# A change to a kernel

A Trainium2 kernel in Tile. Each change is traced through the code before it is run; then its result is given, and at the end why.

## The inputs

From the reference program:

~~~python
kernel_name = 'mk_cond_seq_d2_seqx_r4_d72e26'
~~~

The reference program's inputs, by name, type and shape:

~~~text
x: float32 [32, 256, 256]
cond_2048: float32 [32, 512]
mask_BxS_ff1: float32 [32, 256]
mask_BxS_ik0: int32 [32, 256]
L0_cond_norm_w: float32 [256]
L0_cond_norm_b: float32 [256]
L0_cond_q_w: float32 [256, 256]
L0_cond_q_b: float32 [256]
L0_cond_k_w: float32 [256, 256]
L0_cond_k_b: float32 [256]
L0_cond_v_w: float32 [256, 256]
L0_cond_v_b: float32 [256]
L0_cond_emb_w: float32 [512, 512]
L0_cond_emb_b: float32 [512]
L0_cond_sb_norm_w: float32 [256]
L0_cond_sb_norm_b: float32 [256]
L0_cond_out_w: float32 [256, 256]
L0_cond_out_b: float32 [256]
L1_cond_norm_scale: float32 [256]
L1_cond_norm_bias: float32 [256]
L1_cond_Wq: float32 [256, 256]
L1_cond_bq: float32 [256]
L1_cond_Wk: float32 [256, 256]
L1_cond_bk: float32 [256]
L1_cond_Wv: float32 [256, 256]
L1_cond_bv: float32 [256]
L1_cond_film_emb_W: float32 [512, 512]
L1_cond_film_emb_b: float32 [512]
L1_cond_film_norm_scale: float32 [256]
L1_cond_film_norm_bias: float32 [256]
L1_cond_film_out_W: float32 [256, 256]
L1_cond_film_out_b: float32 [256]
~~~

## The kernel

This version passes the check below. Parts that the changes do not touch are left out, as marked.

~~~python
from contextlib import ExitStack
import concourse.bass as bass
import concourse.tile as tile
from concourse import mybir
from concourse.masks import make_identity
from concourse._compat import with_exitstack
F32 = mybir.dt.float32
F32R = mybir.dt.float32r
I32 = mybir.dt.int32
AF = mybir.ActivationFunctionType
ALU = mybir.AluOpType
AX = mybir.AxisListType
PSUM = bass.MemoryType.PSUM
P = 128
T = 256
D = 256
H = 16
TE = 512
# ... lines 19 to 49 stand in the diff
    return ap.bitcast(F32)
@with_exitstack
def tile_cond_seq(ctx: ExitStack, tc: tile.TileContext, a: dict, out: bass.AP):
# ... lines 53 to 221 stand in the diff
        nc.vector.tensor_tensor(
            keep1.rearrange("p (b c) -> p c b", c=2),
            kpT.rearrange("p (c b) -> p c b", c=2),
# ... lines 225 to 231 stand in the diff
        for j, t in enumerate(tiles):
            st = gp.tile([P, 6], F32, tag="st", name=f"st_{nm}_{j}", bufs=4)
            nc.vector.bn_stats(st, t)
            nc.vector.bn_aggr(mv[:, j, :], st)
        v = gp.tile([P, n], F32, tag=f"lv{n}", name=f"lv_{nm}")
        nc.vector.tensor_scalar(v, mv[:, :, 1], EPS, None, ALU.add)
        ti = gp.tile([P, n], I32, tag=f"li{n}", name=f"li_{nm}")
        nc.vector.tensor_scalar(ti, v.bitcast(I32), 1, None, ALU.logical_shift_right)
        y0 = gp.tile([P, n], I32, tag=f"ly{n}", name=f"ly_{nm}")
        nc.vector.tensor_scalar(y0, ti, -1.0, RSQRT_SEED, ALU.mult, ALU.add)
        cur = y0.bitcast(F32)
        for it, cf in enumerate((1.0, 0.25, 0.0625)):
            ya = gp.tile([P, n], F32, tag=f"la{n}", name=f"la_{nm}_{it}")
            yb = gp.tile([P, n], F32, tag=f"lb{n}", name=f"lb_{nm}_{it}")
            yc = gp.tile([P, n], F32, tag=f"lc{n}", name=f"lc_{nm}_{it}")
            nc.vector.tensor_tensor(ya, cur, cur, ALU.mult)
            nc.vector.scalar_tensor_tensor(yb, ya, cf, v, ALU.mult, ALU.mult)
            nc.vector.scalar_tensor_tensor(yc, yb, 3.0, cur, ALU.subtract, ALU.mult)
            cur = yc
        sc = gp.tile([P, n, 2], F32, tag=f"sc{n}", name=f"sc_{nm}", bufs=3)
        nc.vector.tensor_scalar(sc[:, :, 0], cur, -0.125, None, ALU.mult)
        nc.vector.scalar_tensor_tensor(sc[:, :, 1], cur, 0.125, mv[:, :, 0], ALU.mult, ALU.mult)
        return sc
    def normalize(dst, src, sc, j):
        nc.gpsimd.tensor_scalar(dst, src, sc[:, j, 0:1], sc[:, j, 1:2], ALU.mult, ALU.add)
# ... lines 257 to 263 left out
    def split(src, tag, nm, bufs):
        hi = gp.tile([P, 2, 256], F32R, tag=tag + "h", name=f"{tag}h_{nm}", bufs=bufs)
        lo = gp.tile([P, 2, 256], F32R, tag=tag + "l", name=f"{tag}l_{nm}", bufs=bufs)
        if TM["sp"] == 0:
            nc.gpsimd.tensor_scalar(hi, src, 1.0, 0.0, ALU.mult, ALU.add)
        elif TM["sp"] == 1:
            nc.scalar.copy(hi, src)
        else:
            nc.vector.tensor_copy(hi, src)
        nc.gpsimd.tensor_tensor(lo, src, f32(hi), ALU.subtract)
        return hi, lo
    def ln_split(nm, src, sc, j0, xh=None):
        if xh is None:
            xh = gp.tile([P, 2, 256], F32, tag="x", name=f"xh_{nm}", bufs=3)
        for c in range(2):
            normalize(xh[:, c, :], src[:, c, :], sc, j0 + c)
        return xh
    def transpose_split(nm, xh):
        pt = psg(f"xt_{nm}")
        for dc in range(2):
            for c in range(2):
                nc.tensor.transpose(pt[:, dc, c * P : (c + 1) * P], xh[:, c, dc * P : (dc + 1) * P], ident)
        th = gp.tile([P, 2, 256], F32R, tag="th", name=f"th_{nm}", bufs=3)
        tl = gp.tile([P, 2, 256], F32R, tag="tl", name=f"tl_{nm}", bufs=3)
# ... lines 288 to 315 stand in the diff
                nc.sync.dma_start(f32(KS[sl])[r : r + 2, :, :], mdram[bi, 0:2, :].unsqueeze(1).to_broadcast([2, 8, 256]))
        def trans():
            s = bt[bi]
            s["th"], s["tl"] = transpose_split(f"a{bi}", s["n"])
            s["qk"] = gp.tile([P, 2, 2, 512], F32R, tag="qk", name=f"qk_{bi}", bufs=1)
        def qk(j, fc):
            s = bt[bi]
            w = "qk"[j] + "0"
            bias = (bq0, bk0)[j][:, fc : fc + 1]
            if fc == 0:
                s["pqk"] = psg(f"pj_{j}_{bi}")
            pt = s["pqk"][:, fc, :]
            fs = slice(fc * P, (fc + 1) * P)
            mm3(
                pt,
                [wh[w][:, dc, fs] for dc in range(2)],
                [wl[w][:, dc, fs] for dc in range(2)],
                [s["th"][:, dc, :] for dc in range(2)],
                [s["tl"][:, dc, :] for dc in range(2)],
# ... lines 335 to 337 left out
            ns = slice(fc * 256, (fc + 1) * 256)
            nc.scalar.activation(s["qk"][:, j, 0, ns], pt, AF.Identity, bias=bias)
            nc.vector.scalar_tensor_tensor(s["qk"][:, j, 1, ns], pt, bias, f32(s["qk"])[:, j, 0, ns], ALU.add, ALU.subtract)
        def spill(j):
            s = bt[bi]
            if j == 0:
                s["dr"] = dram.tile([2, 2, 16, 8, 512], F32, tag="dr", name=f"dr_{bi}", bufs=3)
            nc.sync.dma_start(s["dr"][j].rearrange("hl d j m -> (d j) hl m"), f32(s["qk"])[:, j, :, :])
        def spread(j):
            s = bt[bi]
            dst = f32((QS, KS)[j][sl])
# ... lines 349 to 354 left out
        def vproj():
            s = bt[bi]
            pt = psg(f"pv_{bi}")
            for c in range(2):
# ... lines 359 to 369 left out
                nc.scalar.activation(
# ... lines 371 to 373 left out
                    scale=mask0[:, 2 * bi + c : 2 * bi + c + 1],
# ... lines 375 to 395 left out
    def stage_max(bi, t0):
# ... lines 397 to 404 left out
        def nmax():
# ... lines 406 to 409 left out
            nc.vector.scalar_tensor_tensor(nh[:, :, 1, :], mx, -1.0, f32(nh)[:, :, 0, :], ALU.mult, ALU.subtract)
            pt = psg(f"nmt_{bi}")
            for c in range(2):
                nc.tensor.transpose(pt.bitcast(F32R)[0:32, 0, c * P : (c + 1) * P], nh[:, c, :, :].rearrange("p a b -> p (a b)"), identr)
            nt = gp.tile([32, 256], F32R, tag="nt", name=f"nt_{bi}")
            nc.scalar.copy(nt, pt[0:32, 0, :])
            nd = dram.tile([2, 2, 8, 256], F32, tag="nd", name=f"nd_{bi}", bufs=3)
            nc.sync.dma_start(nd.rearrange("hl par j n -> (hl par j) n"), f32(nt))
            for par in range(2):
                r = par * 64 + 50
                nc.sync.dma_start(f32(QS[sl])[r : r + 2, :, :], nd[:, par, :, :])
        for i in range(8):
            at(t0 + i / 8, smax, i // 4, i % 4)
        at(t0 + 1, nmax)
    def stage_att(bi, t0):
        sl = bi % 3
        def stexp(c, g):
            s = bt[bi]
            sp_ = ps_s.tile([P, 2, 2, 256], F32, tag="s", name=f"t_{bi}_{c}_{g}")
            scores(sp_, KS[sl], QS[sl], c, 52, g)
            e = gp.tile([P, 2, 2, 256], F32, tag="e", name=f"e_{bi}_{c}_{g}", bufs=3)
            nc.scalar.activation(e, sp_, AF.Exp)
            s[f"e{c}_{g}"] = e
        def av(g):
            s = bt[bi]
            if g == 0:
                s["yT"] = gp.tile([P, 4, 256], F32, tag="yT", name=f"yT_{bi}", bufs=1)
            for c in range(2):
                e = s[f"e{c}_{g}"]
                for jj in range(2):
                    for par in range(2):
                        h4 = 2 * jj + par
                        nc.tensor.matmul(
                            PAV[h4 * 32 : h4 * 32 + 17, g % 2, :],
                            VA[sl][:, c, 4 * g + h4, :],
                            e[:, par, jj, :],
                            start=(c == 0),
                            stop=(c == 1),
                            tile_position=(0, h4 * 32),
                        )
            if g % 2 == 1:
                nc.scalar.copy(s["yT"][:, g - 1 : g + 1, :], PAV)
# ... lines 452 to 460 stand in the diff
                for g in range(4):
                    nc.tensor.transpose(pt[:, g, :, :].rearrange("p h d -> p (h d)"), yT[:, g, c * P : (c + 1) * P], ident)
                rs = gp.tile([P, 4, 4, 1], F32, tag="rs", name=f"rs_{bi}_{c}")
                nc.vector.reciprocal(rs, pt[:, :, :, 16:17])
                nc.vector.tensor_tensor(
                    st[p][f"y{b}"][:, c, :].rearrange("p (g h d) -> p (g h) d", g=4, h=4),
                    pt[:, :, :, 0:16].rearrange("p g h d -> p (g h) d"),
                    rs.rearrange("p g h o -> p (g h) o").to_broadcast([P, 16, 16]),
                    ALU.mult,
                )
        for g in range(4):
            for c in range(2):
# ... lines 473 to 482 stand in the diff
            for c in range(2):
                normalize(yh[:, c, :], s[f"{ykey}{b}"][:, c, :], s["fsc"], 2 * b + c)
        def silu(b):
# ... lines 486 to 492 stand in the diff
                for c in range(2):
                    nc.tensor.transpose(pt[:, fc, c * P : (c + 1) * P], yh[:, c, fc * P : (fc + 1) * P], ident)
                A, Bs = FA[l][:, fc, bi : bi + 1], FB[l][:, fc, bi : bi + 1]
                nc.scalar.activation(t_[:, fc, :], pt[:, fc, :], AF.Tanh, bias=Bs, scale=A)
                nc.scalar.activation(h[:, fc, :], pt[:, fc, :], AF.Identity, bias=Bs, scale=A)
            nc.vector.scalar_tensor_tensor(h, t_, 1.0, h, ALU.add, ALU.mult)
            s[f"s{l}{b}"] = split(h, "s", f"{l}_{p}_{b}", 2)
        def proj(b):
            s = st[p]
            sh, sl = s[f"s{l}{b}"]
            pt = psg(f"po{l}_{p}_{b}")
            w = f"o{l}"
            for c in range(2):
                ts_ = slice(c * P, (c + 1) * P)
                mm3(
                    pt[:, c, :],
                    [sh[:, fc, ts_] for fc in range(2)],
                    [sl[:, fc, ts_] for fc in range(2)],
                    [wh[w][:, fc, :] for fc in range(2)],
                    [wl[w][:, fc, :] for fc in range(2)],
                    True,
                    True,
                )
# ... lines 516 to 543 stand in the diff
        def kproj(b):
            s = st[p]
            s[f"kE{b}"] = gp.tile([P, 2, 256], F32, tag="kE", name=f"kE_{p}_{b}", bufs=1)
            pt = psg(f"pk1_{p}_{b}")
            for fc in range(2):
                fs = slice(fc * P, (fc + 1) * P)
                mm3(
                    pt[:, fc, :],
                    [wh["k1"][:, dc, fs] for dc in range(2)],
                    [wl["k1"][:, dc, fs] for dc in range(2)],
                    [s[f"th{b}"][:, dc, :] for dc in range(2)],
                    [s[f"tl{b}"][:, dc, :] for dc in range(2)],
# ... lines 556 to 558 left out
                nc.tensor.matmul(pt[:, fc, :], krow[:, fs], KR[p % 2][:, b * 256 : (b + 1) * 256], start=False, stop=True)
# ... lines 560 to 562 left out
            nc.vector.tensor_scalar(nm, mx, -1.0, None, ALU.mult)
            ks = gp.tile([P, 2], F32, tag="kks", name=f"kks_{p}_{b}")
            kr = gp.tile([P, 2], F32, tag="kkr", name=f"kkr_{p}_{b}")
            for fc in range(2):
                nc.scalar.activation(s[f"kE{b}"][:, fc, :], pt[:, fc, :], AF.Exp, bias=nm[:, fc : fc + 1], accum_out=ks[:, fc : fc + 1])
            nc.vector.reciprocal(kr, ks)
            for fc in range(2):
                nc.gpsimd.tensor_scalar(s[f"kE{b}"][:, fc, :], s[f"kE{b}"][:, fc, :], kr[:, fc : fc + 1], 0.0, ALU.mult, ALU.add)
        def vproj(b):
            s = st[p]
            v1 = s[f"v1{b}"] = gp.tile([P, 2, 2, 128], F32, tag="v1", name=f"v1_{p}_{b}", bufs=1)
            pt = psg(f"pv1_{p}_{b}")
            for c in range(2):
                ts_ = slice(c * P, (c + 1) * P)
                mm3(
                    pt[:, c, :],
                    [s[f"th{b}"][:, dc, ts_] for dc in range(2)],
                    [s[f"tl{b}"][:, dc, ts_] for dc in range(2)],
                    [wh["v1"][:, dc, :] for dc in range(2)],
                    [wl["v1"][:, dc, :] for dc in range(2)],
                    True,
# ... lines 584 to 590 stand in the diff
                    AF.Copy,
                    scale=keep1[:, kc : kc + 1],
                )
        def ktrans(b):
            s = st[p]
            kt = s[f"kt{b}"] = gp.tile([P, 2, 256], F32, tag="kt", name=f"kt_{p}_{b}", bufs=1)
            pt = psg(f"ktp_{p}_{b}")
            for c in range(2):
                for fc in range(2):
                    nc.tensor.transpose(pt[:, c, fc * P : (fc + 1) * P], s[f"kE{b}"][:, fc, c * P : (c + 1) * P], ident)
            nc.scalar.copy(kt, pt)
# ... lines 602 to 608 stand in the diff
                    nc.tensor.matmul(pt[:, fc, 0:128], s[f"v1{b}"][:, c, fc, :], kt[:, c, fc * P : (fc + 1) * P], start=(c == 0), stop=(c == 1))
            nc.vector.tensor_tensor(ab[:, :, 0:128], pt[:, :, 0:128], bmask.unsqueeze(1).to_broadcast([P, 2, P]), ALU.mult)
        def qproj(b):
            s = st[p]
            pt = psg(f"pq1_{p}_{b}")
            for c in range(2):
                ts_ = slice(c * P, (c + 1) * P)
                mm3(
                    pt[:, c, :],
                    [s[f"th{b}"][:, dc, ts_] for dc in range(2)],
                    [s[f"tl{b}"][:, dc, ts_] for dc in range(2)],
                    [wh["q1"][:, dc, :] for dc in range(2)],
                    [wl["q1"][:, dc, :] for dc in range(2)],
# ... lines 622 to 625 left out
            nc.vector.tensor_tensor(qs, pt, bq1.unsqueeze(1).to_broadcast([P, 2, 256]), ALU.add)
# ... lines 627 to 629 left out
            nc.vector.tensor_tensor(q4, q4, qm.unsqueeze(2).to_broadcast([P, 32, 16]), ALU.subtract)
            qe = s[f"qe{b}"] = gp.tile([P, 2, 256], F32, tag="qe", name=f"qe_{p}_{b}", bufs=1)
            nc.scalar.activation(qe.rearrange("p c f -> p (c f)"), qs.rearrange("p c f -> p (c f)"), AF.Exp)
        def qtrans(b):
            s = st[p]
            qe = s[f"qe{b}"]
            qt = s[f"qt{b}"] = gp.tile([P, 2, 256], F32, tag="qt", name=f"qt_{p}_{b}", bufs=1)
            pt = psg(f"qtp_{p}_{b}")
            for fc in range(2):
                for c in range(2):
                    nc.tensor.transpose(pt[:, fc, c * P : (c + 1) * P], qe[:, c, fc * P : (fc + 1) * P], ident)
            nc.scalar.copy(qt, pt)
# ... lines 642 to 649 stand in the diff
                    nc.tensor.matmul(pt[:, fc, 0:136], qt[:, fc, c * P : (c + 1) * P], ab[:, fc, :], start=True, stop=True)
                rs = gp.tile([P, 2, 8], F32, tag="rs1", name=f"rs1_{p}_{b}_{c}")
                nc.vector.reciprocal(rs, pt[:, :, 128:136])
                nc.vector.tensor_tensor(
                    s[f"z{b}"][:, c, :].rearrange("p (a h d) -> p a h d", a=2, d=16),
                    pt[:, :, 0:128].rearrange("p a (h d) -> p a h d", d=16),
                    rs.unsqueeze(3).to_broadcast([P, 2, 8, 16]),
                    ALU.mult,
# ... lines 658 to 681 stand in the diff
        stage_att(b, b + TM["att"])
    for _, _, f, args in sorted(todo, key=lambda e: e[:2]):
        f(*args)
_OUT_SHAPE = (32, 256, 256)
def _arrays(i):
    import numpy as np
    def c(v, *idx):
        v = np.asarray(v)
        for ax, ix in enumerate(idx):
            if ix is not None:
                v = np.take(v, ix, axis=ax)
        return np.ascontiguousarray(v)
    f = np.arange(256)
    fc, r = f // 128, f % 128
    qp = fc * 128 + (r % 8) * 16 + r // 8
    hv, d = f // 16, f % 16
    g, jj, par = hv // 4, (hv // 2) % 2, hv % 2
    vp = (jj * 8 + 2 * g + par) * 16 + d
    vp2 = np.concatenate([vp, vp + 256])
    a = {
        "x": c(i["x"]),
# ... lines 703 to 738 stand in the diff
    import numpy as _np
    import concourse.bacc as _bacc
    import concourse.tile as _tile
    from concourse import mybir as _mybir
    from concourse.bass_utils import run_bass_kernel_spmd as _run
    nc = _bacc.Bacc("TRN2", target_bir_lowering=False, num_devices=1)
    arrays, args = {}, {}
    for name, arr in _arrays(inputs).items():
        arrays[f"in_{name}_dram"] = arr
        args[name] = nc.dram_tensor(f"in_{name}_dram", arr.shape, _mybir.dt.from_np(arr.dtype), kind="ExternalInput").ap()
    out = nc.dram_tensor("out_0_dram", _OUT_SHAPE, _mybir.dt.from_np(_np.dtype("float32")), kind="ExternalOutput").ap()
    with _tile.TileContext(nc) as tc:
        tile_cond_seq(tc, args, out)
    r = _run(nc, [arrays], core_ids=[0])
    return r.results[0]["out_0_dram"]
~~~

## The check

Each version is built for the chip and then run in the instruction-level simulator with its race detector on. The run must end, and the outputs must be finite and agree with the reference within bounds. A version can fail by a data race, a semaphore race, a deadlock, NaN or inf, wrong values, a read of memory that it has not written, or a refusal by the build. The simulator fills memory that was never written with NaN and refuses most reads of bytes that still belong to an earlier tile. Tile gives a tile its slot at its first write; tiles of one tag take their slots in the order in which the code first writes them, while other ready work may be reordered; a deadlock over slots is found when the kernel is built. The race detector takes semaphore waits and drains, with what follows from them, as order. Queue order serves between TensorE's matmuls and transposes, except in the row-tile case below; on another engine it does not order a compute instruction's write after an earlier compute instruction's read, whatever the distance. It also counts as data races, when nothing orders them, two engines on one PSUM bank and 32-partition quadrant, reads included; two matmuls from different row tiles of one tiling mode into one bank and quadrant; and two Pool instructions in which different Q7 cores both read or both write the same 16 partitions, the cores being counted from each operand's start partition. A wait on an engine's compute instruction covers its earlier compute instructions. Most reads of SBUF or PSUM bytes last written under another tensor's name are refused, padding included.

## Change 1, to the kernel above

~~~diff
--- before.py
+++ after.py
@@ -19,31 +19,40 @@
 EPS = 1e-5
 NEG = -1.0e30
 RSQRT_SEED = float(0x5F3759DF)
-WNAMES = ["q0", "k0", "v0", "o0", "q1", "k1", "v1", "o1"]
+WNAMES = ["q0", "k0", "v0", "q1", "k1", "v1", "o0", "o1"]
 TM = {
-    "ld": -1.5,
+    "ld": -1.35,
     "stats": 0.7,
     "split": -0.5,
-    "trans": 0.0,
-    "qk": 0.1,
+    "trans": 0.06,
+    "qk": 0.116,
     "spread": 0.6,
-    "v": 0.7,
-    "max": 1.2,
+    "v": 0.88,
+    "max": 1.18,
     "att": 2.5,
-    "av": 0.12,
-    "y": 0.2,
-    "c": 3.8,
+    "av": 0.14,
+    "y": 0.18,
+    "c": 3.938,
     "res": -1.0,
     "fs": 0.05,
     "fb": 0.3,
-    "ft": 0.1,
-    "fp": 0.3,
-    "n1": 0.1,
-    "l1": 0.7,
-    "l1b": 0.5,
-    "l1s": 0.08,
-    "f1": 0.1,
+    "ft0": 0.15,
+    "fp0": 0.83,
+    "ft1": 0.15,
+    "fp1": 0.83,
+    "l1": 1.23,
+    "l1b": 0.745,
+    "tr": 0.7,
+    "kp": 0.75,
+    "vp": 0.80,
+    "kt": 0.85,
+    "qp": 0.90,
+    "at": 0.95,
+    "qt": 1.0,
+    "y1": 1.05,
+    "f1": 3.2,
     "sp": 1,
+    "tail": 2,
 }
 VNAMES = ["nw0", "nb0", "qb0", "kb0", "sw0", "sb0", "nw1", "nb1", "sw1", "sb1", "e0s", "e0b", "e1s", "e1b"]
 def f32(ap):
@@ -53,169 +62,198 @@
     nc = tc.nc
     x_in = a["x"]
     B = x_in.shape[0]
-    NP = B // 2
     const = ctx.enter_context(tc.tile_pool(name="const", bufs=1))
     ps_s = ctx.enter_context(tc.tile_pool(name="ps_s", bufs=2, space=PSUM))
     ps_av = ctx.enter_context(tc.tile_pool(name="ps_av", bufs=1, space=PSUM))
     ps_g = ctx.enter_context(tc.tile_pool(name="ps_g", bufs=3, space=PSUM))
     def psg(name):
         return ps_g.tile([P, 2, 256], F32, tag="g", name=name)
+    gp = ctx.enter_context(tc.tile_pool(name="gp", bufs=2))
+    st = {}
+    bt = {}
+    todo = []
+    def at(t, f, *args):
+        todo.append((t, len(todo), f, args))
     ident = const.tile([P, P], F32, name="ident")
     make_identity(nc, ident)
+    ones_r = const.tile([2, P], F32R, name="ones_r")
+    sel01 = const.tile([P, 1], F32, name="sel01")
+    nident1 = const.tile([P, 1], F32, name="nident1")
     identr = const.tile([P, P], F32R, name="identr")
-    nc.vector.tensor_copy(identr, ident)
-    ones_r = const.tile([P, P], F32R, name="ones_r")
-    nc.vector.memset(f32(ones_r), 1.0)
-    sel01 = const.tile([P, 1], F32, name="sel01")
-    nc.vector.tensor_tensor(sel01, ident[:, 0:1], ident[:, 1:2], ALU.add)
-    nident1 = const.tile([P, 1], F32, name="nident1")
-    nc.vector.tensor_scalar(nident1, ident[:, 1:2], -1.0, None, ALU.mult)
     QS = [const.tile([P, 8, 256], F32R, name=f"QS{i}") for i in range(3)]
     KS = [const.tile([P, 8, 256], F32R, name=f"KS{i}") for i in range(3)]
     VA = [const.tile([P, 2, H, 17], F32, name=f"VA{i}") for i in range(3)]
     KR = [const.tile([3, 512], F32R, name=f"KR{i}") for i in range(2)]
-    for i in range(3):
-        nc.gpsimd.memset(f32(QS[i]), 1.0)
-        nc.gpsimd.memset(f32(KS[i]), 1.0)
-        nc.gpsimd.memset(VA[i], 1.0)
-    for i in range(2):
-        nc.vector.memset(f32(KR[i]), 1.0)
     PAV = ps_av.tile([P, 2, 256], F32, name="PAV")
-    nc.vector.memset(PAV, 0.0)
     bmask = const.tile([P, P], F32, name="bmask")
     hsel = const.tile([P, 8], F32, name="hsel")
-    nc.gpsimd.memset(hsel, 1.0)
-    nc.gpsimd.affine_select(out=hsel, in_=hsel, pattern=[[-16, 8]], compare_op=ALU.is_ge, fill=0.0, base=0, channel_multiplier=1)
-    nc.gpsimd.affine_select(out=hsel, in_=hsel, pattern=[[16, 8]], compare_op=ALU.is_ge, fill=0.0, base=15, channel_multiplier=-1)
-    nc.vector.tensor_copy(bmask.rearrange("p (a b) -> p a b", b=16), hsel.unsqueeze(2).to_broadcast([P, 8, 16]))
     ABD = [const.tile([P, 2, 136], F32, name=f"ABD{i}") for i in range(2)]
-    for i in range(2):
-        for c in range(2):
-            nc.vector.tensor_copy(ABD[i][:, c, 128:136], hsel)
     wh, wl = {}, {}
+    for nm in WNAMES:
+        wh[nm] = const.tile([P, 2, 256], F32R, name=f"wh_{nm}")
+        wl[nm] = const.tile([P, 2, 256], F32R, name=f"wl_{nm}")
     bq0 = const.tile([P, 2], F32, name="bq0")
     bk0 = const.tile([P, 2], F32, name="bk0")
     vrow = [const.tile([2, 256], F32R, name=f"vrow{i}") for i in range(2)]
     krow = const.tile([3, 256], F32R, name="krow")
     bq1 = const.tile([P, 256], F32, name="bq1")
-    ob = [const.tile([P, 256], F32, name=f"ob{i}") for i in range(2)]
+    ob = const.tile([P, 2, 256], F32, name="ob")
     FA = [const.tile([P, 2, B], F32, name=f"FA{i}") for i in range(2)]
     FB = [const.tile([P, 2, B], F32, name=f"FB{i}") for i in range(2)]
     mask0 = const.tile([P, 2 * B], F32, name="mask0")
     keep1 = const.tile([P, 2 * B], F32, name="keep1")
+    vT = const.tile([P, len(VNAMES), 2], F32, name="vT")
+    vv = {v: vT[:, j, :] for j, v in enumerate(VNAMES)}
     dram = ctx.enter_context(tc.tile_pool(name="dram", bufs=2, space=bass.MemoryType.DRAM))
     mdram = dram.tile([B, 3, 256], F32, name="mdram", bufs=1)
-    for i in range(2):
-        nc.sync.dma_start(ob[i], a[f"ob{i}"].unsqueeze(0).to_broadcast([P, 256]))
-    with tc.tile_pool(name="setup", bufs=2) as sp:
-        vecs = sp.tile([2 * len(VNAMES), P], F32, name="vecs", bufs=1)
-        for j, v in enumerate(VNAMES):
-            nc.sync.dma_start(vecs[2 * j : 2 * j + 2, :], a[v].rearrange("(c p) -> c p", p=P))
-        vT = const.tile([P, len(VNAMES), 2], F32, name="vT")
+    raw = {}
+    def tmp2(name):
+        return gp.tile([P, 2, 256], F32, tag="yh", name=name)
+    def load_w(i):
+        raw[i] = gp.tile([P, 2, 2, 256], F32, tag="e", name=f"w_{i}", bufs=3)
+        nc.sync.dma_start(raw[i], a["wall"][2 * i : 2 * i + 2].rearrange("w (c p) f -> p w c f", p=P))
+    def setup_vec():
+        vecs = tmp2("vecs").rearrange("p a b -> p (a b)")[0 : 2 * len(VNAMES), 0:P]
+        nc.sync.dma_start(vecs, a["vecs"])
         pt = psg("vT_ps")
         nc.tensor.transpose(pt[:, 0, 0 : 2 * len(VNAMES)], vecs, ident[: 2 * len(VNAMES), : 2 * len(VNAMES)])
         nc.vector.tensor_copy(vT.rearrange("p a b -> p (a b)"), pt[:, 0, 0 : 2 * len(VNAMES)])
-        vv = {v: vT[:, j, :] for j, v in enumerate(VNAMES)}
-        for nm in WNAMES:
-            w = sp.tile([P, 2, 256], F32, tag="wraw", name=f"w_{nm}", bufs=3)
-            nc.sync.dma_start(w, a["w_" + nm].rearrange("(c p) f -> p c f", p=P))
-            wf = w
-            l = nm[1]
-            if nm[0] != "o":
-                wf = sp.tile([P, 2, 256], F32, tag="wf", name=f"wf_{nm}")
-                for dc in range(2):
+    def setup_small():
+        nc.vector.tensor_copy(identr, ident)
+        nc.vector.memset(f32(ones_r), 1.0)
+        nc.vector.tensor_tensor(sel01, ident[:, 0:1], ident[:, 1:2], ALU.add)
+        nc.vector.tensor_scalar(nident1, ident[:, 1:2], -1.0, None, ALU.mult)
+        nc.vector.memset(PAV, 0.0)
+    def setup_slot(i):
+        nc.gpsimd.memset(f32(QS[i]), 1.0)
+        nc.gpsimd.memset(f32(KS[i]), 1.0)
+        nc.gpsimd.memset(VA[i], 1.0)
+    def setup_l1():
+        for i in range(2):
+            nc.vector.memset(f32(KR[i]), 1.0)
+        nc.gpsimd.memset(hsel, 1.0)
+        nc.gpsimd.affine_select(out=hsel, in_=hsel, pattern=[[-16, 8]], compare_op=ALU.is_ge, fill=0.0, base=0, channel_multiplier=1)
+        nc.gpsimd.affine_select(out=hsel, in_=hsel, pattern=[[16, 8]], compare_op=ALU.is_ge, fill=0.0, base=15, channel_multiplier=-1)
+        nc.vector.tensor_copy(bmask.rearrange("p (a b) -> p a b", b=16), hsel.unsqueeze(2).to_broadcast([P, 8, 16]))
+        for i in range(2):
+            for c in range(2):
+                nc.vector.tensor_copy(ABD[i][:, c, 128:136], hsel)
+    def setup_w(i):
+        nm = WNAMES[i]
+        w = raw[i // 2][:, i % 2, :, :]
+        wf = w
+        l = nm[1]
+        if nm[0] != "o":
+            wf = tmp2(f"wf_{nm}")
+            for dc in range(2):
+                if i < 2:
                     nc.vector.tensor_scalar(wf[:, dc, :], w[:, dc, :], vv["nw" + l][:, dc : dc + 1], None, ALU.mult)
-            h = const.tile([P, 2, 256], F32R, name=f"wh_{nm}")
-            lo = const.tile([P, 2, 256], F32R, name=f"wl_{nm}")
-            nc.vector.tensor_copy(h, wf)
-            nc.vector.tensor_tensor(lo, wf, f32(h), ALU.subtract)
-            wh[nm], wl[nm] = h, lo
-            if nm in ("q0", "k0"):
-                pb = psg(f"pb_{nm}")
-                for fc in range(2):
-                    for dc in range(2):
-                        nc.tensor.matmul(pb[:, 0, fc : fc + 1], w[:, dc, fc * P : (fc + 1) * P], vv["nb0"][:, dc : dc + 1], start=(dc == 0), stop=(dc == 1))
-                nc.vector.tensor_tensor(bq0 if nm == "q0" else bk0, pb[:, 0, 0:2], vv["qb0" if nm == "q0" else "kb0"], ALU.add)
-            elif nm[0] != "o":
-                nbb = sp.tile([P, 2, P], F32, tag="nbb", name=f"nbb_{nm}")
-                nc.vector.tensor_copy(nbb, vv["nb" + l].unsqueeze(2).to_broadcast([P, 2, P]))
-                pb = psg(f"pb_{nm}")
-                for dc in range(2):
-                    nc.tensor.matmul(pb[:, 0, :], nbb[:, dc, :], w[:, dc, :], start=(dc == 0), stop=(dc == 1))
-                bb = sp.tile([P, 256], F32, tag="bb", name=f"bb_{nm}")
-                nc.sync.dma_start(bb, a["b_" + nm].unsqueeze(0).to_broadcast([P, 256]))
-                if nm == "q1":
-                    nc.vector.tensor_tensor(bq1, pb[:, 0, :], bb, ALU.add)
                 else:
-                    bt = sp.tile([P, 256], F32, tag="bt", name=f"bt_{nm}")
-                    nc.vector.tensor_tensor(bt, pb[:, 0, :], bb, ALU.add)
-                    bh = sp.tile([P, 256], F32R, tag="bh", name=f"bh_{nm}")
-                    nc.vector.tensor_copy(bh, bt)
-                    if nm == "k1":
-                        t3 = sp.tile([3, 256], F32, tag="t3", name="t3")
-                        nc.vector.scalar_tensor_tensor(t3, f32(bh)[0:3], nident1[0:3], bt[0:3], ALU.mult, ALU.add)
-                        nc.vector.tensor_scalar(krow, t3, sel01[0:3], ident[0:3, 2:3], ALU.mult, ALU.add)
-                    else:
-                        nc.vector.scalar_tensor_tensor(vrow[int(l)], f32(bh)[0:2], nident1[0:2], bt[0:2], ALU.mult, ALU.add)
-        cT = sp.tile([P, 4, B], F32, name="cT", bufs=1)
-        nc.sync.dma_start(cT, a["condT"].rearrange("(c p) b -> p c b", p=P))
-        th = sp.tile([P, 4, B], F32, name="th", bufs=1)
+                    nc.gpsimd.tensor_scalar(wf[:, dc, :], w[:, dc, :], vv["nw" + l][:, dc : dc + 1], 0.0, ALU.mult, ALU.add)
+        if i < 2:
+            nc.vector.tensor_copy(wh[nm], wf)
+            nc.vector.tensor_tensor(wl[nm], wf, f32(wh[nm]), ALU.subtract)
+        else:
+            nc.scalar.copy(wh[nm], wf)
+            nc.gpsimd.tensor_tensor(wl[nm], wf, f32(wh[nm]), ALU.subtract)
+    def setup_bqk(i):
+        nm = WNAMES[i]
+        w = raw[i // 2][:, i % 2, :, :]
+        pb = psg(f"pb_{nm}")
+        for fc in range(2):
+            for dc in range(2):
+                nc.tensor.matmul(pb[:, 0, fc : fc + 1], w[:, dc, fc * P : (fc + 1) * P], vv["nb0"][:, dc : dc + 1], start=(dc == 0), stop=(dc == 1))
+        nc.vector.tensor_tensor(bq0 if nm == "q0" else bk0, pb[:, 0, 0:2], vv["qb0" if nm == "q0" else "kb0"], ALU.add)
+    def load_brow():
+        raw["b"] = gp.tile([P, 2, 2, 256], F32, tag="e", name="brow", bufs=3)
+        nc.sync.dma_start(raw["b"].rearrange("p a b f -> p (a b f)"), a["brow"].rearrange("r f -> (r f)").unsqueeze(0).to_broadcast([P, 4 * 256]))
+    def setup_b(i):
+        nm = WNAMES[i]
+        l = nm[1]
+        w = raw[i // 2][:, i % 2, :, :]
+        t = tmp2(f"nbb_{nm}")
+        nbb = t.rearrange("p a b -> p (a b)")[:, 0:256].rearrange("p (a b) -> p a b", b=P)
+        nc.vector.tensor_copy(nbb, vv["nb" + l].unsqueeze(2).to_broadcast([P, 2, P]))
+        pb = psg(f"pb_{nm}")
+        for dc in range(2):
+            nc.tensor.matmul(pb[:, 0, :], nbb[:, dc, :], w[:, dc, :], start=(dc == 0), stop=(dc == 1))
+        bb = raw["b"].rearrange("p a b f -> p (a b) f")[:, i - 2, :]
+        if nm == "q1":
+            nc.vector.tensor_tensor(bq1, pb[:, 0, :], bb, ALU.add)
+            return
+        t = tmp2(f"bt_{nm}")
+        bt_, b3 = t[:, 0, :], t[:, 1, :]
+        nc.vector.tensor_tensor(bt_, pb[:, 0, :], bb, ALU.add)
+        bh = gp.tile([P, 2, 256], F32R, tag="th", name=f"bh_{nm}", bufs=3)[:, 0, :]
+        nc.vector.tensor_copy(bh, bt_)
+        if nm == "k1":
+            nc.vector.scalar_tensor_tensor(b3[0:3], f32(bh)[0:3], nident1[0:3], bt_[0:3], ALU.mult, ALU.add)
+            nc.vector.tensor_scalar(krow, b3[0:3], sel01[0:3], ident[0:3, 2:3], ALU.mult, ALU.add)
+        else:
+            nc.vector.scalar_tensor_tensor(vrow[int(l)], f32(bh)[0:2], nident1[0:2], bt_[0:2], ALU.mult, ALU.add)
+    def load_ob():
+        nc.sync.dma_start(ob.rearrange("p a f -> p (a f)"), a["ob"].rearrange("r f -> (r f)").unsqueeze(0).to_broadcast([P, 512]))
+    def setup_cond():
+        t = tmp2("cond").rearrange("p a b -> p (a b)")
+        raw["se"] = gp.tile([P, 2, 256], F32, tag="y", name="se", bufs=3).rearrange("p a b -> p (a b)")
+        cT, th, hc, se = t[:, 0 : 4 * B], t[:, 4 * B : 8 * B], t[:, 8 * B : 12 * B], raw["se"][:, 0 : 4 * B]
+        nc.sync.dma_start(cT.rearrange("p (c b) -> p c b", b=B), a["condT"].rearrange("(c p) b -> p c b", p=P))
         nc.scalar.activation(th, cT, AF.Tanh, scale=0.5)
-        hc = sp.tile([P, 4, B], F32, name="hc", bufs=1)
         nc.vector.tensor_scalar(hc, cT, 0.5, None, ALU.mult)
-        se = sp.tile([P, 4, B], F32, name="se", bufs=1)
         nc.vector.scalar_tensor_tensor(se, th, 1.0, hc, ALU.add, ALU.mult)
-        for l in range(2):
-            ew = sp.tile([P, 4, 512], F32, tag="ew", name=f"ew{l}")
-            nc.sync.dma_start(ew, a[f"ew{l}"].rearrange("(c p) f -> p c f", p=P))
-            pe_ = psg(f"film{l}")
-            pf = pe_.rearrange("p a b -> p (a b)").rearrange("p (f b) -> p f b", b=128)
-            for f in range(4):
-                for c in range(4):
-                    nc.tensor.matmul(pf[:, f, 0:B], ew[:, c, f * P : (f + 1) * P], se[:, c, :], start=(c == 0), stop=(c == 3))
-            ebs, ebb, sw, sb = vv[f"e{l}s"], vv[f"e{l}b"], vv[f"sw{l}"], vv[f"sb{l}"]
-            for c in range(2):
-                s1 = sp.tile([P, B], F32, tag="s1", name=f"s1_{l}_{c}")
-                nc.vector.tensor_scalar(s1, pf[:, c, 0:B], ebs[:, c : c + 1], 1.0, ALU.add, ALU.add)
-                nc.vector.tensor_scalar(FA[l][:, c, :], s1, sw[:, c : c + 1], 0.5, ALU.mult, ALU.mult)
-                s2 = sp.tile([P, B], F32, tag="s2", name=f"s2_{l}_{c}")
-                nc.vector.tensor_scalar(s2, pf[:, 2 + c, 0:B], ebb[:, c : c + 1], None, ALU.add)
-                s3 = sp.tile([P, B], F32, tag="s3", name=f"s3_{l}_{c}")
-                nc.vector.scalar_tensor_tensor(s3, s1, sb[:, c : c + 1], s2, ALU.mult, ALU.add)
-                nc.vector.tensor_scalar(FB[l][:, c, :], s3, 0.5, None, ALU.mult)
-        m0 = sp.tile([B, 256], F32, name="m0", bufs=1)
+    def load_ew(l, k):
+        raw[f"ew{l}{k}"] = gp.tile([P, 2, 2, 256], F32, tag="e", name=f"ew_{l}_{k}", bufs=3)
+        nc.sync.dma_start(raw[f"ew{l}{k}"].rearrange("p c a f -> p c (a f)"), a[f"ew{l}"][k * 256 : (k + 1) * 256].rearrange("(c p) f -> p c f", p=P))
+    def setup_film(l):
+        pe_ = psg(f"film{l}")
+        pf = pe_.rearrange("p a b -> p (a b)").rearrange("p (f b) -> p f b", b=128)
+        se = raw["se"].rearrange("p (c b) -> p c b", b=B)
+        for f in range(4):
+            for c in range(4):
+                ew = raw[f"ew{l}{c // 2}"].rearrange("p c a f -> p c (a f)")[:, c % 2, :]
+                nc.tensor.matmul(pf[:, f, 0:B], ew[:, f * P : (f + 1) * P], se[:, c, :], start=(c == 0), stop=(c == 3))
+        ebs, ebb, sw, sb = vv[f"e{l}s"], vv[f"e{l}b"], vv[f"sw{l}"], vv[f"sb{l}"]
+        t = tmp2(f"film_t{l}").rearrange("p a b -> p (a b)")
+        for c in range(2):
+            s1, s2, s3 = (t[:, (3 * c + k) * B : (3 * c + k + 1) * B] for k in range(3))
+            nc.vector.tensor_scalar(s1, pf[:, c, 0:B], ebs[:, c : c + 1], 1.0, ALU.add, ALU.add)
+            nc.vector.tensor_scalar(FA[l][:, c, :], s1, sw[:, c : c + 1], 0.5, ALU.mult, ALU.mult)
+            nc.vector.tensor_scalar(s2, pf[:, 2 + c, 0:B], ebb[:, c : c + 1], None, ALU.add)
+            nc.vector.scalar_tensor_tensor(s3, s1, sb[:, c : c + 1], s2, ALU.mult, ALU.add)
+            nc.vector.tensor_scalar(FB[l][:, c, :], s3, 0.5, None, ALU.mult)
+    def setup_mask0():
+        t = gp.tile([P, 2, 256], F32, tag="kt", name="m0_t", bufs=1)
+        m0, mb = t[0:B, 0, :], t[0:B, 1, :]
         nc.sync.dma_start(m0, a["mask0"])
-        m1i = sp.tile([B, 256], I32, name="m1i", bufs=1)
+        t2 = gp.tile([P, 2, 256], F32, tag="kE", name="m1_t", bufs=1)
+        m1i, m1 = t2.bitcast(I32)[0:B, 0, :], t2[0:B, 1, :]
         nc.sync.dma_start(m1i, a["mask1"])
-        m1f = sp.tile([B, 256], F32, name="m1f", bufs=1)
-        nc.vector.tensor_copy(m1f, m1i)
-        m1 = sp.tile([B, 256], F32, name="m1", bufs=1)
-        nc.vector.tensor_scalar(m1, m1f, 1.0, None, ALU.is_equal)
-        mb = sp.tile([B, 256], F32, name="mb", bufs=1)
+        nc.vector.tensor_copy(m1, m1i)
+        nc.vector.tensor_scalar(m1, m1, 1.0, None, ALU.is_equal)
         nc.vector.tensor_scalar(mb, m0, -1.0, 1.0, ALU.mult, ALU.add)
-        mb2 = sp.tile([B, 256], F32, name="mb2", bufs=1)
-        nc.vector.tensor_scalar(mb2, mb, -1000000.0, None, ALU.mult)
-        mrow = sp.tile([B, 3, 256], F32R, name="mrow", bufs=1)
-        nc.vector.tensor_copy(mrow[:, 0, :], mb2)
-        nc.vector.tensor_tensor(mrow[:, 1, :], mb2, f32(mrow)[:, 0, :], ALU.subtract)
+        nc.vector.tensor_scalar(mb, mb, -1000000.0, None, ALU.mult)
+        mrow = gp.tile([P, 2, 2, 256], F32R, tag="e", name="mrow", bufs=3).rearrange("p a b f -> p (a b) f")[0:B, 0:3, :]
+        nc.vector.tensor_copy(mrow[:, 0, :], mb)
+        nc.vector.tensor_tensor(mrow[:, 1, :], mb, f32(mrow)[:, 0, :], ALU.subtract)
         nc.vector.tensor_scalar(mrow[:, 2, :], m1, NEG, None, ALU.mult)
         nc.sync.dma_start(mdram, f32(mrow))
+        raw["m"] = (m0, m1)
+    def setup_mask1():
+        m0, m1 = raw["m"]
         pm = psg("pm")
         for c in range(2):
             nc.tensor.transpose(pm[:, 0, c * B : (c + 1) * B], m0[:, c * P : (c + 1) * P], ident[:B, :B])
         nc.vector.tensor_copy(mask0.rearrange("p (b c) -> p c b", c=2), pm[:, 0, 0 : 2 * B].rearrange("p (c b) -> p c b", c=2))
-        kp = sp.tile([B, 256], F32, name="kp", bufs=1)
-        nc.vector.tensor_scalar(kp, m1, -1.0, 1.0, ALU.mult, ALU.add)
+        nc.vector.tensor_scalar(m1, m1, -1.0, 1.0, ALU.mult, ALU.add)
         for c in range(2):
-            nc.tensor.transpose(pm[:, 1, c * B : (c + 1) * B], kp[:, c * P : (c + 1) * P], ident[:B, :B])
-        kpT = sp.tile([P, 2 * B], F32, name="kpT", bufs=1)
+            nc.tensor.transpose(pm[:, 1, c * B : (c + 1) * B], m1[:, c * P : (c + 1) * P], ident[:B, :B])
+        t = gp.tile([P, 2, 256], F32, tag="qt", name="kpT_t", bufs=1).rearrange("p a b -> p (a b)")
+        kpT, onesf, anyk = t[:, 0 : 2 * B], t[:, 128:256], t[:, 256 : 256 + 3 * B].rearrange("p (k b) -> p k b", b=B)
         nc.vector.tensor_copy(kpT, pm[:, 1, 0 : 2 * B])
-        onesf = sp.tile([P, P], F32, name="onesf", bufs=1)
         nc.vector.memset(onesf, 1.0)
         pn = psg("pn")
         for c in range(2):
             nc.tensor.matmul(pn[:, 0, 0:B], onesf, kpT[:, c * B : (c + 1) * B], start=(c == 0), stop=(c == 1))
-        anyk = sp.tile([P, 3, B], F32, name="anyk", bufs=1)
         nc.vector.tensor_scalar(anyk[:, 0, :], pn[:, 0, 0:B], 1.0, None, ALU.min)
         nc.vector.reciprocal(anyk[:, 1, :], anyk[:, 0, :])
         nc.vector.tensor_tensor(anyk[:, 2, :], anyk[:, 0, :], anyk[:, 1, :], ALU.mult)
@@ -225,7 +263,40 @@
             anyk[:, 2:3, :].to_broadcast([P, 2, B]),
             ALU.mult,
         )
-    gp = ctx.enter_context(tc.tile_pool(name="gp", bufs=2))
+    T0 = -1.6
+    at(T0, setup_vec)
+    at(T0, load_w, 0)
+    at(T0, setup_small)
+    at(T0 + 0.01, setup_mask0)
+    at(T0 + 0.01, setup_slot, 0)
+    at(-0.6, setup_w, 0)
+    at(-0.6, setup_bqk, 0)
+    at(-0.55, setup_w, 1)
+    at(-0.55, setup_bqk, 1)
+    at(-0.5, load_w, 1)
+    at(-0.5, load_brow)
+    at(0.3, setup_mask1)
+    at(0.3, setup_w, 2)
+    at(0.31, setup_b, 2)
+    at(0.5, setup_slot, 1)
+    at(0.9, setup_slot, 2)
+    at(1.0, setup_w, 3)
+    at(1.0, setup_b, 3)
+    at(1.1, load_w, 2)
+    at(1.2, setup_w, 4)
+    at(1.2, setup_b, 4)
+    at(1.3, setup_w, 5)
+    at(1.3, setup_b, 5)
+    at(1.3, setup_cond)
+    at(1.4, load_w, 3)
+    at(1.5, setup_w, 6)
+    at(1.55, setup_w, 7)
+    at(1.6, load_ob)
+    for l in range(2):
+        for k in range(2):
+            at(1.6 + 0.3 * l + 0.05 * k, load_ew, l, k)
+        at(1.8 + 0.3 * l, setup_film, l)
+    at(1.9, setup_l1)
     def ln_scalars(tiles, nm):
         n = len(tiles)
         mv = gp.tile([P, n, 2], F32, tag=f"mv{n}", name=f"mv_{nm}", bufs=3)
@@ -288,28 +359,24 @@
         nc.scalar.copy(th, pt)
         nc.vector.tensor_tensor(tl, pt, f32(th), ALU.subtract)
         return th, tl
-    st = {}
-    bt = {}
-    todo = []
-    def at(t, f, *args):
-        todo.append((t, len(todo), f, args))
-    def stage_ln(p, t0):
+    def stage_ln(grp, t0):
         def load():
-            for b in range(2):
-                s = bt[2 * p + b] = {}
-                s["x"] = gp.tile([P, 2, 256], F32, tag="x", name=f"x_{p}_{b}", bufs=3)
-                nc.sync.dma_start(s["x"], x_in[2 * p + b].rearrange("(c p) d -> p c d", p=P))
+            for bi in grp:
+                s = bt[bi] = {}
+                s["x"] = gp.tile([P, 2, 256], F32, tag="x", name=f"x_{bi}", bufs=3)
+                nc.sync.dma_start(s["x"], x_in[bi].rearrange("(c p) d -> p c d", p=P))
         def stats():
-            sc = ln_scalars([bt[2 * p + c // 2]["x"][:, c % 2, :] for c in range(4)], f"a{p}")
-            for b in range(2):
-                bt[2 * p + b]["sc"] = sc
+            sc = ln_scalars([bt[bi]["x"][:, c, :] for bi in grp for c in range(2)], f"a{grp[0]}")
+            for b, bi in enumerate(grp):
+                bt[bi]["sc"] = sc
+                bt[bi]["b"] = b
         at(t0, load)
         at(t0 + TM["stats"], stats)
     def stage_a(bi, t0):
         sl = bi % 3
         def split_():
             s = bt[bi]
-            s["n"] = ln_split(f"a{bi}", s["x"], s["sc"], 2 * (bi % 2), s["x"])
+            s["n"] = ln_split(f"a{bi}", s["x"], s["sc"], 2 * s["b"], s["x"])
         def masks():
             for par in range(2):
                 r = par * 64 + 48
@@ -452,9 +519,7 @@
         def yout():
             s = bt[bi]
             yT = s["yT"]
-            p, b = bi // 2, bi % 2
-            if b == 0:
-                st[p] = {}
+            p, b = where[bi]
             st[p][f"y{b}"] = gp.tile([P, 2, 256], F32, tag="y", name=f"y_{bi}", bufs=3)
             for c in range(2):
                 pt = psg(f"yt_{bi}_{c}").rearrange("p a b -> p (a b)").rearrange("p (g h d) -> p g h d", g=4, h=4)
@@ -473,10 +538,11 @@
                 at(t0 + (2 * g + c) / 8, stexp, c, g)
             at(t0 + (2 * g + 2) / 8 + TM["av"], av, g)
         at(t0 + 1 + TM["y"], yout)
-    def stage_film(p, l, ykey, tn):
+    def stage_film(p, grp, l, ykey, tn):
+        nb = len(grp)
         def norm():
             s = st[p]
-            s["fsc"] = ln_scalars([s[f"{ykey}{c // 2}"][:, c % 2, :] for c in range(4)], f"f{l}_{p}")
+            s["fsc"] = ln_scalars([s[f"{ykey}{c // 2}"][:, c % 2, :] for c in range(2 * nb)], f"f{l}_{p}")
         def scale(b):
             s = st[p]
             yh = s[f"yh{l}{b}"] = gp.tile([P, 2, 256], F32, tag="yh", name=f"yh{l}_{p}_{b}")
@@ -486,7 +552,7 @@
             s = st[p]
             yh = s[f"yh{l}{b}"]
             pt = psg(f"ft{l}_{p}_{b}")
-            bi = 2 * p + b
+            bi = grp[b]
             h = gp.tile([P, 2, 256], F32, tag="h", name=f"h_{l}_{p}_{b}")
             t_ = gp.tile([P, 2, 256], F32, tag="t", name=f"t_{l}_{p}_{b}")
             for fc in range(2):
@@ -516,28 +582,31 @@
             res = s["res"][:, 2 * b : 2 * b + 2, :]
             nc.vector.tensor_tensor(res, pt, res, ALU.add)
         at(tn, norm)
-        for b in range(2):
-            t = tn + TM["fs"] + TM["fb"] * b
-            at(t, scale, b)
-            at(t + TM["ft"], silu, b)
-            at(t + TM["fp"], proj, b)
-    def stage_c(p, t0):
+        for b in range(nb):
+            t = tn + TM["fb"] * b
+            at(t + TM["fs"], scale, b)
+            at(t + TM[f"ft{l}"], silu, b)
+            at(t + TM[f"fp{l}"], proj, b)
+    def stage_c(p, grp, t0):
+        nb = len(grp)
         def residual():
             s = st[p]
-            s["res"] = gp.tile([P, 4, 256], F32, tag="res", name=f"res_{p}")
-            for b in range(2):
-                nc.sync.dma_start(s["res"][:, 2 * b : 2 * b + 2, :], x_in[2 * p + b].rearrange("(c p) d -> p c d", p=P))
-                nc.sync.dma_start(f32(KR[p % 2])[2:3, b * 256 : (b + 1) * 256], mdram[2 * p + b : 2 * p + b + 1, 2, :])
-            for c in range(4):
-                nc.gpsimd.tensor_tensor(s["res"][:, c, :], s["res"][:, c, :], ob[0], ALU.add)
+            s["res"] = gp.tile([P, 4, 256], F32, tag="res", name=f"res_{p}", bufs=3)
+            for b, bi in enumerate(grp):
+                nc.sync.dma_start(s["res"][:, 2 * b : 2 * b + 2, :], x_in[bi].rearrange("(c p) d -> p c d", p=P))
+            for c in range(2 * nb):
+                nc.gpsimd.tensor_tensor(s["res"][:, c, :], s["res"][:, c, :], ob[:, 0, :], ALU.add)
+        def kmask():
+            for b, bi in enumerate(grp):
+                nc.sync.dma_start(f32(KR[p % 2])[2:3, b * 256 : (b + 1) * 256], mdram[bi : bi + 1, 2, :])
         def norm():
             s = st[p]
-            s["zsc"] = ln_scalars([s["res"][:, c, :] for c in range(4)], f"c{p}")
+            s["zsc"] = ln_scalars([s["res"][:, c, :] for c in range(2 * nb)], f"c{p}")
         def split_(b):
             s = st[p]
             s[f"n{b}"] = ln_split(f"c{p}_{b}", s["res"][:, 2 * b : 2 * b + 2, :], s["zsc"], 2 * b)
             for c in range(2):
-                nc.gpsimd.tensor_tensor(s["res"][:, 2 * b + c, :], s["res"][:, 2 * b + c, :], ob[1], ALU.add)
+                nc.gpsimd.tensor_tensor(s["res"][:, 2 * b + c, :], s["res"][:, 2 * b + c, :], ob[:, 1, :], ALU.add)
         def trans(b):
             s = st[p]
             s[f"th{b}"], s[f"tl{b}"] = transpose_split(f"c{p}_{b}", s[f"n{b}"])
@@ -584,7 +653,7 @@
                     False,
                 )
                 nc.tensor.matmul(pt[:, c, :], ones_r[0:2, :], vrow[1], start=False, stop=True)
-                kc = 2 * (2 * p + b) + c
+                kc = 2 * grp[b] + c
                 nc.scalar.activation(
                     v1[:, c, :, :],
                     pt[:, c, :].rearrange("p (a f) -> p a f", a=2),
@@ -602,7 +671,7 @@
         def attn(b):
             s = st[p]
             kt = s[f"kt{b}"]
-            ab = ABD[b]
+            ab = ABD[grp[b] % 2]
             pt = psg(f"at_{p}_{b}")
             for fc in range(2):
                 for c in range(2):
@@ -642,8 +711,8 @@
         def y1(b):
             s = st[p]
             qt = s[f"qt{b}"]
-            ab = ABD[b]
-            s[f"z{b}"] = gp.tile([P, 2, 256], F32, tag="z", name=f"z_{p}_{b}", bufs=2)
+            ab = ABD[grp[b] % 2]
+            s[f"z{b}"] = gp.tile([P, 2, 256], F32, tag="z", name=f"z_{p}_{b}", bufs=3)
             for c in range(2):
                 pt = psg(f"y1_{p}_{b}_{c}")
                 for fc in range(2):
@@ -658,24 +727,30 @@
                 )
         def store(b):
             s = st[p]
-            nc.sync.dma_start(out[2 * p + b].rearrange("(c p) d -> p c d", p=P), s["res"][:, 2 * b : 2 * b + 2, :])
+            nc.sync.dma_start(out[grp[b]].rearrange("(c p) d -> p c d", p=P), s["res"][:, 2 * b : 2 * b + 2, :])
         at(t0 + TM["res"], residual)
-        stage_film(p, 0, "y", t0)
-        t1 = t0 + TM["fs"] + TM["fb"] + TM["fp"] + TM["n1"]
+        stage_film(p, grp, 0, "y", t0)
+        t1 = t0 + TM["l1"]
+        at(t1 - 0.2, kmask)
         at(t1, norm)
-        for b in range(2):
+        for b in range(nb):
             at(t1 + 0.02 + 0.05 * b, split_, b)
-            t2 = t1 + TM["l1"] + TM["l1b"] * b
-            at(t2, trans, b)
-            for i, f in enumerate((kproj, vproj, ktrans, qproj, attn, qtrans, y1)):
-                at(t2 + TM["l1s"] * (i + 1), f, b)
-        t3 = t1 + TM["l1"] + TM["l1b"] + 7 * TM["l1s"] + TM["f1"]
-        stage_film(p, 1, "z", t3)
-        for b in range(2):
-            at(t3 + TM["fs"] + TM["fb"] * b + TM["fp"] + 0.1, store, b)
-    for p in range(NP):
-        stage_ln(p, 2 * p + TM["ld"])
-        stage_c(p, 2 * p + 1 + TM["c"])
+            t2 = t1 + TM["l1b"] * b
+            at(t2 + TM["tr"], trans, b)
+            for k, f in (("kp", kproj), ("vp", vproj), ("kt", ktrans), ("qp", qproj), ("at", attn), ("qt", qtrans), ("y1", y1)):
+                at(t2 + TM[k], f, b)
+        t3 = t0 + TM["f1"]
+        stage_film(p, grp, 1, "z", t3)
+        for b in range(nb):
+            at(t3 + TM["fb"] * b + TM["fp1"] + 0.1, store, b)
+    singles = B - TM["tail"]
+    groups = [[b, b + 1] for b in range(0, singles, 2)] + [[b] for b in range(singles, B)]
+    where = {bi: (p, b) for p, g in enumerate(groups) for b, bi in enumerate(g)}
+    for g in [[0], [1]] + [[b, b + 1] for b in range(2, B, 2)]:
+        stage_ln(g, g[0] + TM["ld"])
+    for p, grp in enumerate(groups):
+        st[p] = {}
+        stage_c(p, grp, grp[-1] + TM["c"])
     for b in range(B):
         stage_a(b, b)
         stage_max(b, b + TM["max"])
@@ -703,36 +778,39 @@
         "condT": c(np.asarray(i["cond_2048"]).T),
         "mask0": c(i["mask_BxS_ff1"]),
         "mask1": c(i["mask_BxS_ik0"]),
-        "w_q0": c(i["L0_cond_q_w"], None, qp),
-        "w_k0": c(i["L0_cond_k_w"], None, qp),
-        "w_v0": c(i["L0_cond_v_w"], None, vp),
-        "w_o0": c(i["L0_cond_out_w"], vp),
-        "w_q1": c(i["L1_cond_Wq"]),
-        "w_k1": c(i["L1_cond_Wk"]),
-        "w_v1": c(i["L1_cond_Wv"]),
-        "w_o1": c(i["L1_cond_film_out_W"]),
+        "wall": np.stack(
+            [
+                c(i["L0_cond_q_w"], None, qp),
+                c(i["L0_cond_k_w"], None, qp),
+                c(i["L0_cond_v_w"], None, vp),
+                c(i["L1_cond_Wq"]),
+                c(i["L1_cond_Wk"]),
+                c(i["L1_cond_Wv"]),
+                c(i["L0_cond_out_w"], vp),
+                c(i["L1_cond_film_out_W"]),
+            ]
+        ),
         "ew0": c(i["L0_cond_emb_w"], None, vp2),
         "ew1": c(i["L1_cond_film_emb_W"]),
-        "nw0": c(i["L0_cond_norm_w"]),
-        "nb0": c(i["L0_cond_norm_b"]),
-        "qb0": c(i["L0_cond_q_b"], qp),
-        "kb0": c(i["L0_cond_k_b"], qp),
-        "sw0": c(i["L0_cond_sb_norm_w"], vp),
-        "sb0": c(i["L0_cond_sb_norm_b"], vp),
-        "nw1": c(i["L1_cond_norm_scale"]),
-        "nb1": c(i["L1_cond_norm_bias"]),
-        "sw1": c(i["L1_cond_film_norm_scale"]),
-        "sb1": c(i["L1_cond_film_norm_bias"]),
-        "e0s": c(i["L0_cond_emb_b"], vp),
-        "e0b": c(i["L0_cond_emb_b"], vp + 256),
-        "e1s": c(np.asarray(i["L1_cond_film_emb_b"])[:256]),
-        "e1b": c(np.asarray(i["L1_cond_film_emb_b"])[256:]),
-        "b_v0": c(i["L0_cond_v_b"], vp),
-        "b_q1": c(i["L1_cond_bq"]),
-        "b_k1": c(i["L1_cond_bk"]),
-        "b_v1": c(i["L1_cond_bv"]),
-        "ob0": c(i["L0_cond_out_b"]),
-        "ob1": c(i["L1_cond_film_out_b"]),
+        "vecs": np.concatenate(
+            [
+                c(i["L0_cond_norm_w"]),
+                c(i["L0_cond_norm_b"]),
+                c(i["L0_cond_q_b"], qp),
+                c(i["L0_cond_k_b"], qp),
+                c(i["L0_cond_sb_norm_w"], vp),
+                c(i["L0_cond_sb_norm_b"], vp),
+                c(i["L1_cond_norm_scale"]),
+                c(i["L1_cond_norm_bias"]),
+                c(i["L1_cond_film_norm_scale"]),
+                c(i["L1_cond_film_norm_bias"]),
+                c(i["L0_cond_emb_b"], vp),
+                c(i["L0_cond_emb_b"], vp + 256),
+                c(i["L1_cond_film_emb_b"]),
+            ]
+        ).reshape(28, 128),
+        "brow": np.stack([c(i["L0_cond_v_b"], vp), c(i["L1_cond_bq"]), c(i["L1_cond_bk"]), c(i["L1_cond_bv"])]),
+        "ob": np.stack([c(i["L0_cond_out_b"]), c(i["L1_cond_film_out_b"])]),
     }
     return a
 def kernel(**inputs):
~~~

### Trace

1. Hunks in order.
 - Constants: `WNAMES` is reordered, `TM` timings move, `ft0/fp0/ft1/fp1`, `tr`…`y1` and `tail` appear.
 - Setup: the `setup` pool goes. `gp` opens early. Setup work becomes scheduled functions that borrow the tags `e`, `yh`, `th`, `y`, `kt`, `kE`, `qt`. `ones_r` shrinks to `[2, P]` and `ob` becomes one tile.
 - `at(...)` list for setup, times -1.6 to 2.1.
 - `stage_ln` takes a group; `s["b"]` indexes `sc`.
 - `yout`, `stage_film`, `stage_c`: groups through `where`/`grp`; `res` and `z` get 3 buffers; `kmask` splits off; `ABD[grp[b] % 2]`.
 - Driver: 15 pairs and two singles.
 - Host arrays: `wall`, `vecs`, `brow`, `ob`.

2. Host order against device order. `vecs` holds twelve vectors of 256 and one of 512: 3584 = 28·128, in the order of `VNAMES`, the last 512 being e1s then e1b. `wall` stacks q0, k0, v0, q1, k1, v1, o0, o1, equal to the new `WNAMES`. `brow` is v0, q1, k1, v1, read at `i - 2` for i = 2..5. All agree.

3. Does tag `e` (3 slots) lock up during setup? First-write order: w_0 (-1.6), mrow (-1.59), w_1 and brow (-0.5), w_2 (1.1), w_3 (1.4), ew00, ew01 (1.6, 1.65), ew10, ew11 (1.9, 1.95), then attention from 2.5. w_0's last readers are `setup_w(1)`/`setup_bqk(1)` at -0.55; mrow's is the store to `mdram`. At -0.5 the live ones are w_1 and brow. At 1.1 w_1 is finished (`at(1.0, setup_b, 3)`) and brow remains until 1.3. The films end at 1.8 and 2.1. Never more than three are live.

4. The other borrowed tags. `kt`/`kE` hold m0 and m1 until `setup_mask1` at 0.3; `qt` holds kpT inside that function; layer 1 first wants them after 6.9. `se` sits in `y` from 1.3 to 2.1, and the first `yout` is at 3.68. `yh` (2 slots) holds at most nbb and bt_ together. In `setup_film`, `raw["se"]` is the full 512 columns, viewed as 16 by 32; only c = 0..3, columns 0..127, are read, and `se` wrote exactly those. `vecs` reads back only the 28x128 that its DMA wrote.

5. Writer before reader for each constant. vT at -1.6 precedes `setup_w(0)` at -0.6. `setup_mask1` at 0.3 and vrow[0] at 0.31 precede `vproj` at 0.88. bq0/bk0 at -0.6/-0.55 precede `qk` at 0.116 or later. `setup_slot(1)` at 0.5 and `setup_slot(2)` at 0.9 precede the spreads near 1.6 and 2.6; the exact time of `masks` is left out, though a tie at 0.5 would still put the setup entry first, since its `len(todo)` is lower. `ob` at 1.6 precedes `residual` at 3.938. FA/FB by 2.1 precede `silu` at 5.088. KR and ABD (`setup_l1`, 1.9) precede `kmask` at 5.968.

6. Attention and `e`: `av` moves from 0.12 to 0.14. Exp (c=1, g=1) is at 0.375, av(0) at 0.25 + 0.14 = 0.39. So in code order a fourth `e` tile is wanted before the first two are read for the last time; formerly av(0) stood at 0.37. Can this deadlock? The blocked item is one ScalarE exp. av(0) reads e0_0 and e1_0 and writes PAV; it needs no new `e`, no `ps_s` tile and nothing from that exp. It is ready work and may go ahead, freeing two slots. For odd g, `nc.scalar.copy(..., PAV)` depends on av, and av(2) on that copy. At the batch boundary, exp(1,0) of b+1 at b+3.625 waits for av(3) at b+3.64, again independent. A delay, without a cycle.

7. yT has one buffer: av(3) at b+3.64, yout at b+3.68, next av(0) at b+3.89. Code order holds. VA: `vproj` of b+3 at b+3.88 follows av(3) of b at b+3.64, so values are not overwritten early.

8. Tag `x`, 3 slots. Loads [0] at -1.35, [1] at -0.35, [2,3] at 0.65: x1, x2, x3 are live, three. In steady state (mod 2) layer-1 tiles run 0.188–0.868 and 0.238–1.613, the odd x until 1.06, and two loads come at 0.65. These loads wait for `trans` at 0.868 and 1.06. Does anything before those need the new loads? `stats` is at 1.35, later. No cycle.

9. `res`, 3 slots: allocated at 2p+3.938, stored at 2p+9.368, so three live. Tail: p=15 at 32.938 waits for p=12's store at 33.368; its first projection is at 34.768. p=16 at 33.938 waits for p=13's store at 35.368, while its projection is at 35.768. Neither store depends on the waiting tile.

10. Split tag `s`, 2 slots: l0 lives 1.088–1.768 and 1.388–2.068, l1 0.288–0.968 and 0.588–1.268 (mod 2); two at most. Tail: p13's second l1 split at 34.588 meets p15 (until 34.768) and its own first (until 34.968). It waits for p15's proj, whose `res` came free in step 9. That closes.

11. One-buffer layer-1 tags at the tail. p14 b=1: kp 35.663, kt 35.763, at 35.863, qt 35.913, y1 35.963. p15: kp 35.918, vp 35.968, kt 36.018, qp 36.068, qt 36.168. Each new tile follows its predecessor's last reader. z: t3 = t0+3.2 follows y1 of b=1 at t0+3.025.

12. Indices. Singles have 2·nb = 2 columns and new tags `mv2`, `sc2` etc.; only written halves of `res` are read. `s["b"]` is 0 for groups [0], [1], and 0/1 in pairs, while `where` maps 30 to (15,0), 31 to (16,0). KR[p % 2] is rewritten by p16 at 35.968, after p14's kproj at 35.663.

13. Operands. GpSimd takes only SBUF operands here (`wf`, `w`, `wh`), PSUM being read by VectorE and ScalarE, as the Trainium skill's PSUM page demands. Transposes stay within one bank. `ones_r[0:2, :]` fits `[2, P]`.

14. Space per partition. Constants: QS+KS 49152, weights 32768, VA 6528, the rest about 16288: 104736. Visible large `gp` tags: x, th, tl, y, z 30720; e and res 24576; qk 8192; yT, yh, h, t 16384; s 8192; five single tags 10240; nt 2048: 100352. The sum is 205088, with about 208 KiB usable by the SBUF page. About 7,700 bytes remain for qs (2048 or 4096) and small tiles of some 2.5 KiB. Lines naming some of these are left out, so this is close but appears to fit.

15. Weighing. No certain fault was met. The riskiest new access is the fourth `e` tile ahead of av, closed by av's reads needing nothing from it (`e = s[f"e{c}_{g}"]`); space and unseen stage_a timings are the remaining doubts. The forecast is a pass.

Verdict before the run: it passes the check (chance of passing: 77 in 100).

### Result

The version passed the check.

## Why change 1 passed

A near version deadlocked:

~~~text
DeadlockException: Deadlock detected!
Tile res_16_15689 (needed by I-15690, InstDMACopy from kernel.py::596) is waiting for a slot of tag 'res' of pool 'gp' (bufs=2); all of that tag's slots are held by res_14_14868, res_15_15277.
If the tiles on a line above must be live at the same time, raise bufs= for their tag or give some of them another tag.
  line 825, in kernel: with _tile.TileContext(nc) as tc:
~~~

From that version to this one:

~~~diff
--- before.py
+++ after.py
@@ -592,10 +592,12 @@
         def residual():
             s = st[p]
-            s["res"] = gp.tile([P, 4, 256], F32, tag="res", name=f"res_{p}")
+            s["res"] = gp.tile([P, 4, 256], F32, tag="res", name=f"res_{p}", bufs=3)
             for b, bi in enumerate(grp):
                 nc.sync.dma_start(s["res"][:, 2 * b : 2 * b + 2, :], x_in[bi].rearrange("(c p) d -> p c d", p=P))
-                nc.sync.dma_start(f32(KR[p % 2])[2:3, b * 256 : (b + 1) * 256], mdram[bi : bi + 1, 2, :])
             for c in range(2 * nb):
                 nc.gpsimd.tensor_tensor(s["res"][:, c, :], s["res"][:, c, :], ob[:, 0, :], ALU.add)
+        def kmask():
+            for b, bi in enumerate(grp):
+                nc.sync.dma_start(f32(KR[p % 2])[2:3, b * 256 : (b + 1) * 256], mdram[bi : bi + 1, 2, :])
         def norm():
             s = st[p]
@@ -711,5 +713,5 @@
             qt = s[f"qt{b}"]
             ab = ABD[grp[b] % 2]
-            s[f"z{b}"] = gp.tile([P, 2, 256], F32, tag="z", name=f"z_{p}_{b}", bufs=2)
+            s[f"z{b}"] = gp.tile([P, 2, 256], F32, tag="z", name=f"z_{p}_{b}", bufs=3)
             for c in range(2):
                 pt = psg(f"y1_{p}_{b}_{c}")
@@ -730,4 +732,5 @@
         stage_film(p, grp, 0, "y", t0)
         t1 = t0 + TM["l1"]
+        at(t1 - 0.2, kmask)
         at(t1, norm)
         for b in range(nb):
~~~

The place most easily broken is `res` at the one-batch tail. Group 16 allocates it at 33.938, just one unit after group 15, while group 14's last store is at 37.368.

The near version had two slots there, and its message says so: `res_16_15689` waits while `res_14_14868` and `res_15_15277` hold both. Waiting alone is no cycle. The cycle that closes is likely this one, since the message names only `res`. Group 16's `trans` at 36.868 needs `res_16` through `ln_split` and first-writes a tile of tag `g`. Group 14's layer-1 `proj` calls at 36.968 and 37.268 come later in that tag. By the check's rule, tiles of one tag are first written in code order, so those projections wait for group 16, and the store that frees `res_14` waits for them.

With `bufs=3`, `res_16` waits for group 13 instead. Its last `proj` is at 35.268 and its store at 35.368, both ahead of 36.868, so no cycle remains.

The same diff also mends the mask row. In the near version group 16 wrote `KR[0]` at 33.938, before group 14's `kproj` of b=0 at 34.918, so batch 28 would have read batch 31's mask (not run). `at(t1 - 0.2, kmask)` puts that write at 35.968, after group 14's last `kproj` at 35.663.

The trace in hindsight. Step 9 decided it: three `res` slots, with group 16 waiting for group 13's store at 35.368. Step 12 closed the mask row correctly, 35.968 after 35.663. 

Step 9 closed on "Neither store depends on the waiting tile" without checking the order of tag `g`. That order is what likely turns a wait into a deadlock with two slots; with three it holds. Step 15 ranked the fourth `e` tile as riskiest, while the near run points to `res`.

The pass settles the build's space and slot doubts, including step 14, which rested on left-out lines for `qs` and small tiles. It settles nothing about a chip.

To carry over. When paired groups become singles at a pipeline's tail, recompute each long-lived tile's slot wait against the first writes of every other shared tag, and check rewritten constant rows against the older group's last read.
